# A change to a kernel

A Trainium2 kernel in raw Bass. Each change is traced through the code before it is run; then its result is given, and at the end why.

## The inputs

From the reference program:

~~~python
kernel_name = 'mk_seq_postln_d1_jaxref_r8_7b13cb'
~~~

The reference program's inputs, by name, type and shape:

~~~text
L0_attn_hidden_states: float32 [4, 512, 512]
L0_attn_Wq: float32 [512, 512]
L0_attn_Wk: float32 [128, 512]
L0_attn_Wv: float32 [128, 512]
L0_attn_Wo: float32 [512, 512]
L0_ffn_w1: float32 [1792, 512]
L0_ffn_mean_w1: float32 [1792, 512]
L0_ffn_w2: float32 [512, 1792]
L0_ffn_mean_w2: float32 [512, 1792]
L0_ffn_w3: float32 [1792, 512]
L0_ffn_mean_w3: float32 [1792, 512]
~~~

## The kernel

This version passes the check below. Parts that the changes do not touch are left out, as marked.

~~~python
from contextlib import ExitStack
import numpy as np
import concourse.bass as bass
from concourse import mybir
F32 = mybir.dt.float32
F32R = mybir.dt.float32r
BF16 = mybir.dt.bfloat16
ALU = mybir.AluOpType
ACT = mybir.ActivationFunctionType
AX_X = mybir.AxisListType.X
P = 128
B, S, D = 4, 512, 512
NH, NKV, HD = 32, 8, 16
GH = NH // NKV
F = 1792
KT = D // P
QT = S // P
NT = F // P
# ... lines 19 to 24 stand in the diff
U1 = [(0, 0, 4), (1, 0, 2), (1, 2, 2)] + [(t, h, 1) for t in (2, 3) for h in range(GH)]
U2 = [(t, h, 1) for t in (0, 1) for h in range(GH)] + [(2, 0, 2), (2, 2, 2), (3, 0, 4)]
NU = len(U1)
LAST2 = [max(n for n, u in enumerate(U2) if u[0] == t) for t in range(QT)]
LAG = 2
NCO = NT
V_TILE, K_TILE = 5, 4
PROJECT = {0: (V_TILE, "cur"), 1: (2, "cur"), 2: (3, "cur"), 4: (0, "nxt"), 5: (K_TILE, "nxt"), 6: (1, "nxt")}
PROJECT_AT = (3, 5, 7, 9)
# ... lines 34 to 39 stand in the diff
X_LOAD = (0, 6)
FIRST_CO = (6, 10)
ROPE_AT = (9, 10)
ADD_AT, STAT_AT, MAX_AT, DEN_AT = 1, 3, 3, 2
ADD_LAST, STAT_LAST, MAX_LAST = 4, 5, 5
MAX_TURN, MAX_TURN_LAST = 3, 4
TURN_AT, TURN_COPY = 9, 1
ROPE_LAST = 0
TURN = {1: 0, 3: 1}
ROPES = {1: 3, 2: 4, 4: 5, 5: 6, 6: 7}
SPLIT_X = {(2, 10): (0, 1), (4, 0): (2,), (4, 1): (3,)}
FIRST = ((K_TILE, 0), (0, 1), (1, 2))
N_ROPE = 5
OUT_STEP = 4
NORM_EARLY = (2, 4)
WEIGHT_LOAD, WEIGHT_DIFF = 4, 6
SIGN_AT = {(7, 2): 0, (7, 5): 1, (7, 8): 2}
WEIGHT_AT = {(0, 0): 0, (0, 4): 1, (1, 0): 2}
GATE_AT = (1, 2, 3, 5, 6, 7, 8, 9)
TURN_AT_B = ((3, 5, 7, 9), (2, 4, 6, 8), (2, 4, 6, 8))
VECTOR_TURNS = (1, 3, 4, 5, 6, 7, 9, 11)
def uses(prev, cur, nxt):
    have, order = {"prev": prev, "cur": cur, "nxt": nxt}, []
    for st in range(NKV):
# ... lines 64 to 67 left out
        if st in PROJECT and have[PROJECT[st][1]]:
            order.append(("project", st))
        if st in TURN and cur:
# ... lines 71 to 76 left out
class Section:
# ... lines 78 to 92 left out
    def behind(self, st, lag):
        g = st - lag
        if g >= 0:
            return (self.b * NKV + g, g) if self.cur else None
        return (self.b * NKV + g, g + NKV) if self.prev else None
    def tile(self, st, lag):
        g = self.behind(st, lag)
# ... lines 100 to 112 left out
BANKS_P1, BANKS_P2, BANK_O, BANK_G = (0, 1), (2, 3, 5), 4, 6
# ... lines 114 to 117 left out
def layer(nc, xt, x, wqkv, wo, wall, cos, sin, ident, identf, mask, out):
    with ExitStack() as top:
        def sem(name):
            return top.enter_context(nc.semaphore(name))
        wq_in = [sem(f"wq_in{i}") for i in range(KT)]
        raw_in = sem("raw_in")
# ... lines 124 to 137 left out
        added = sem("added")
        hi_out = sem("hi_out")
        rest = sem("rest")
        mid_out = sem("mid_out")
        lo_out = sem("lo_out")
        q_in = [[sem(f"q_in{i}_{part}") for part in range(3)] for i in range(4)]
        k_kept = [sem(f"k_kept{part}") for part in range(3)]
        k_in = [sem(f"k_in{i}") for i in range(2)]
        p1_done = sem("p1_done")
        p1_free = sem("p1_free")
        max_split = sem("max_split")
        max_part = sem("max_part")
# ... lines 150 to 155 stand in the diff
        den_in = sem("den_in")
        den_inv = sem("den_inv")
        inv_kept = sem("inv_kept")
        inv_in = sem("inv_in")
        o_norm = sem("o_norm")
        o_high = sem("o_high")
        o_split = sem("o_split")
        co_in = [sem(f"co_in{i}") for i in range(2)]
        co_diff = sem("co_diff")
        co_abs = sem("co_abs")
        var_out = sem("var_out")
        std_out = sem("std_out")
# ... lines 168 to 193 left out
        PS = top.enter_context(nc.psum_tensor("PS", [P, 8, 512], F32))
# ... lines 195 to 213 left out
        inv_dram = nc.dram_tensor("inv_dram", (KT, 2 * GH, S), F32, kind="Internal").ap()
        k_dram = nc.dram_tensor("k_dram", (3, HD, NKV, S), BF16, kind="Internal").ap()
        with ExitStack() as ctx:
            def sb(name, shape, dt):
                return ctx.enter_context(nc.sbuf_tensor(name, shape, dt))
            NC = NH * HD + 2 * NKV * HD
            NM = 3 * GH * QT
            woH, woL = sb("woH", [P, KT, D], F32R), sb("woL", [P, KT, D], F32R)
            idb, mkw = sb("idb", [P, P], BF16), sb("mkw", [P, S], BF16)
            mk = mkw[:, S - P:S]
            Oe = sb("Oe", [P, S], F32)
            Oc = sb("Oc", [P, KT, S], F32)
            den, inv = sb("den", [P, 2 * GH * S // P], F32), sb("inv", [P, 2 * GH * S // P], F32)
            Inv = sb("Inv", [P, S], F32)
            OH, OL = sb("OH", [P, KT, S], F32R), sb("OL", [P, KT, S], F32R)
            negM = sb("negM", [P, 2, GH, QT], F32)
            mp_all = sb("mp", [P, P], BF16)
            mp = mp_all[:, 0:NM].rearrange("p (a h t) -> p a h t", a=3, h=GH)
            mT = sb("mT", [NM, P], BF16)
            with ExitStack() as first:
                def sb1(name, shape, dt):
                    return first.enter_context(nc.sbuf_tensor(name, shape, dt))
                wqH, wqL = sb1("wqH", [P, KT, NC], F32R), sb1("wqL", [P, KT, NC], F32R)
                xH, xL = sb1("xH", [P, KT, S], F32R), sb1("xL", [P, KT, S], F32R)
                xraw = sb1("xraw", [P, 2, S], F32)
                cs, sn = sb1("cs", [P, S], F32), sb1("sn", [P, S], F32)
                vT = sb1("vT", [P, S], F32)
                masked = sb1("masked", [P, 3, S], BF16)
                rp = sb1("rp", [P, 2, S], F32)
                parts = sb1("parts", [P, 3, S], BF16)
# ... lines 244 to 249 stand in the diff
                WH.append(sb(f"WH{i}", [P, 3, 512], F32R))
                WL.append(sb(f"WL{i}", [P, 3, 512], F32R))
            weight_buffers(0)
            XH, XL = sb("XH", [P, B, KT, S], F32R), sb("XL", [P, B, KT, S], F32R)
            weight_buffers(1)
            sg = sb("sg", [P, 2, S], F32)
            hH, hL = sb("hH", [P, 2, S], F32R), sb("hL", [P, 2, S], F32R)
            hb, hf = sb("hb", [P, S], F32), sb("hf", [P, S], F32)
            raw = Qs[:].rearrange("p h s -> p (h s)").bitcast(F32)
            Q0 = NH * S // 2 - KT * (NC + D)
            raw_q = raw[:, Q0:Q0 + KT * NC].rearrange("p (k n) -> p k n", k=KT)
            raw_o = Oc
            Pt, at_ = [], 0
            for t in range(QT):
                w = S - P * t
                Pt.append(Pt_all[:, at_:at_ + GH * w].rearrange("p (h w) -> p h w", h=GH))
                at_ += GH * w
            def first_x(k):
                return xraw[:, k] if k < 2 else rp[:, k - 2]
            def first_parts(n):
                return masked if n == 1 else parts
# ... lines 271 to 273 left out
            def part_free(eng, ps, b, part):
                tile, times = before(ps, b)
                if tile == K_TILE:
                    eng.wait_ge(k_kept[part], times * 16)
                else:
                    eng.wait_ge(q_in[tile][part], times * 16 * Q_PARTS.count(part))
            def g_bank(parity):
                return PS[:, BANK_G + parity, :]
# ... lines 282 to 287 left out
            with nc.Block() as block:
                @block.sync
                def _(sp):
                    for k in range(KT):
                        sp.dma_start(first_x(k), xt[0, :, k, :]).then_inc(x0_in[k], 16)
                        sp.dma_start(raw_q[:, k], wqkv[:, k]).then_inc(wq_in[k], 16)
                    for dst, src in ((cs[:], cos), (sn[:], sin), (idb[:], ident), (mk, mask), (idf[:], identf)):
                        sp.dma_start(dst, src).then_inc(raw_in, 16)
                    sp.dma_start(raw_o[:], wo).then_inc(wo_in, 16)
                    def load(i, par):
                        for t in range(3):
                            sp.dma_start(Wr[par][:, t], wall[t, i]).then_inc(w_in[par], 16)
                    def load_xt(b, k):
                        hold(sp, xsplit, b * KT + k - 1, passed)
                        sp.dma_start(xraw[:, k % 2, :], xt[b, :, k, :]).then_inc(xt_in[k % 2], 16)
                    def stack_q(i, r, part, done):
                        hold(sp, done, r + 1, passed)
# ... lines 305 to 311 stand in the diff
                        sp.dma_start(k_dram[part], parts[:, part, :]).then_inc(k_kept[part], 16)
                    def stack_k(b, half):
                        for part in range(3):
# ... lines 315 to 328 stand in the diff
                                stack_k(b, 0)
                        else:
                            stack_q(tile, r, part, done)
                    def keep_inverse(t):
                        if t:
                            hold(sp, den_inv, t[0] + 1, passed)
                            sp.dma_start(inv_dram[t[1]], inv[:]).then_inc(inv_kept, 16)
                    def spread(t):
                        if t:
                            hold(sp, o_norm, t[0] + 1, passed)
                            hold(sp, inv_kept, t[0] * 16 + 16, passed)
                            sp.dma_start(Inv[:], inv_dram[t[1]].unsqueeze(1).broadcast_to([2 * GH, HD, S])
                                         ).then_inc(inv_in, 16)
                    def gather(g):
# ... lines 343 to 345 left out
                        for h in range(GH):
                            row = HD * (GH * (g[1] % 2) + h)
                            sp.dma_start(Oc[row:row + HD, g[1] // 2, :], Oe[2 * HD * h:2 * HD * h + HD, :]).then_inc(o_kept, 16)
                    def section(sec):
                        b = sec.b
                        for st in range(NKV):
# ... lines 352 to 354 left out
                            if st == 2 and sec.cur and sec.prev:
                                hold(sp, p2_done, b * NKV * NU, passed)
# ... lines 357 to 365 left out
                            if mine and ps in (4, 5, 6):
                                last = {4: 1, 5: 3, 6: 3}[ps]
                                hold(sp, p2_done, (b * NKV + last + 1) * NU, passed)
                            if mine and ps in (1, 2) and sec.prev:
                                last = {1: 5, 2: 7}[ps]
                                hold(sp, p2_done, (b * NKV + last + 1 - NKV) * NU, passed)
# ... lines 372 to 374 left out
                            g = sec.behind(st, 3)
                            if g:
# ... lines 377 to 379 left out
                                half = 64 * (g[1] % 2)
                                sp.dma_start(den[half:half + 64, :], Oe[HD:P:2 * HD, :].rearrange("h (c x) -> h c x", x=den.shape[1])
# ... lines 382 to 395 left out
                    for tile, r in FIRST:
                        for part in range(3):
                            if r != 1 or part == 0:
                                stacks(tile, 0, r, part)
# ... lines 400 to 412 left out
                @block.gpsimd
                def _(pool):
# ... lines 415 to 419 left out
                    def split_max(g):
                        m = negM[:, g[1] % 2]
                        hold(pool, max_in, g[0] * 16 + 16, passed)
                        hold(pool, p1_free, g[0] * NU + NU + 2, passed)
# ... lines 424 to 428 left out
                        pool.wait_ge(max_part, g[0] * 3 + 3)
                        pool.tensor_tensor(mp[:, 2], m, mp[:, 1], ALU.subtract).then_inc(max_split, 1)
                    def rope_add(r, n):
                        pool.wait_ge(g_free, n + 3)
                        pool.tensor_tensor(rp[:, 0], rp[:, 0], rp[:, 1], ALU.add).then_inc(added, 1)
                    def remainder(r):
                        pool.wait_ge(hi_out, r + 1)
                        pool.tensor_tensor(rp[:, 1], rp[:, 0], parts[:, 0], ALU.subtract).then_inc(rest, 1)
                    def low(r):
                        pool.wait_ge(mid_out, r + 1)
                        pool.tensor_tensor(parts[:, 2], rp[:, 1], parts[:, 1], ALU.subtract).then_inc(lo_out, 1)
                    def split_x(b, k):
# ... lines 441 to 446 stand in the diff
                        o = Oc[:, t[1], :]
                        pool.tensor_tensor(o, o, Inv[:], ALU.mult).then_inc(o_norm, 1)
                    def diff(b, c):
                        pool.wait_ge(co_in[c % 2], (b * (NCO // 2) + c // 2 + 1) * 16)
                        pool.tensor_tensor(co[:, c % 2, 0], co[:, c % 2, 0], co[:, c % 2, 1],
                                           ALU.subtract).then_inc(co_diff, 1)
                    def section(sec):
                        b = sec.b
                        for st in range(NKV):
                            ps = st - 1 if st else 7
                            mine = ps in ROPES and sec.has(PROJECT[ps][1])
                            r = ROPES.get(ps, 0) + b * N_ROPE
                            if sec.behind(st, 1):
                                split_max(sec.behind(st, 1))
                            if not sec.prev and st == 0:
                                for k in range(KT):
                                    pool.wait_ge(wo_high, k + 1)
                                    pool.tensor_tensor(woL[:, k], raw_o[:, k], woH[:, k].bitcast(F32), ALU.subtract
                                                       ).then_inc(wo_split, 1)
                            if sec.nxt and st in (3, 4):
                                split_x(b + 1, 2 * st - 6)
                                split_x(b + 1, 2 * st - 5)
                            if mine:
# ... lines 470 to 475 stand in the diff
                            if t and st in NORM_EARLY:
                                normalise(t)
# ... lines 478 to 483 stand in the diff
                                normalise(t)
                            t = split_tile(sec, st)
                            if t:
# ... lines 487 to 492 stand in the diff
                                weight_diff(0, 1)
                        if sec.prev:
                            pool.wait_ge(var_out, b)
                            pool.tensor_tensor(rs[:], sd[:], expo[:], ALU.pow).then_inc(std_out, 1)
                            pool.wait_ge(std_out, b)
                            pool.tensor_tensor(shift[:], mean[:], rs[:], ALU.mult).then_inc(shift_out, 1)
                    for k in range(KT):
                        split_x(0, k)
                    sections(Run(pool, section))
                    with pool.Fori(1, PAIRS) as it:
                        weight_diff(it, 0)
# ... lines 504 to 510 left out
                    for b in range(B):
# ... lines 512 to 514 left out
                        pool.tensor_tensor(shift[:], mean[:], rs[:], ALU.mult).then_inc(shift2_out, 1)
                        if b == 0:
                            low_h(2)
                @block.scalar
                def _(act):
# ... lines 520 to 522 left out
                    def sigmoid(n, par):
                        act.wait_ge(gu_done, n * 2 + 1)
                        act.wait_ge(h_out, n + 1)
                        act.activation(sg[:, par], PS[:, 2 * par, :], ACT.Sigmoid).then_inc(sig_out, 1)
# ... lines 527 to 532 left out
                    def pair(it, first, last):
                        for u in range(UNITS):
                            i, b = u // B, u % B
                            if not (last and u == UNITS - 1) and not (first and u == 0):
                                sigmoid(it * UNITS + u + 1, (u + 1) % 2)
                            if last and it * UNITS + u + 1 in SHARED:
# ... lines 539 to 543 left out
                            if b < 3 and not (last and i == 1) and not (first and i == 0):
                                sign(it * 6 + 3 * i + 3, (i + 1) % 2, b)
                            if last and i == 1:
                                for done in {0: (), B - 1: (B - 2, B - 1)}.get(b, (b - 1,)):
                                    std(done)
                    def turned_high(n):
                        act.wait_ge(t_done, n + 1)
                        act.activation(XH[:, n // KT, n % KT, :], PS[:, turn_bank(n), :], ACT.Copy).then_inc(t_high, 1)
# ... lines 552 to 554 left out
                    def high(r, to=parts, ro=rp):
                        act.wait_ge(added, r + 1)
                        act.activation(to[:, 0], ro[:, 0], ACT.Copy).then_inc(hi_out, 1)
                    def middle(r, to=parts, ro=rp):
                        act.wait_ge(rest, r + 1)
                        act.activation(to[:, 1], ro[:, 1], ACT.Copy).then_inc(mid_out, 1)
                    def exp_unit(g, n):
                        t, h, m = U2[n]
                        w = S - P * t
                        act.wait_ge(p2_done, g[0] * NU + n + 1)
                        if h == 0 and t % 2 == 0:
                            act.wait_ge(pv_done, g[0] * 2 + t // 2 + 1)
                        act.activation(Pt[t][:, h:h + m, :],
                                       PS[:, BANKS_P2[(g[0] * NU + n) % 3], 0:m * w].rearrange("p (m w) -> p m w", m=m),
                                       ACT.Exp, scale=SCALE).then_inc(exped, 1)
                    def o_copy(g):
# ... lines 571 to 574 left out
                        act.activation(Oe[:], PS[:, BANK_O, :], ACT.Copy).then_inc(o_out, 1)
# ... lines 576 to 585 left out
                    def section(sec):
                        b = sec.b
                        for st in range(NKV):
# ... lines 589 to 591 left out
                            g = sec.behind(st, LAG)
# ... lines 593 to 598 left out
                            for n in range(NU):
# ... lines 600 to 612 left out
                                if n == (MAX_SEND_LAST if st == NKV - 1 else MAX_SEND) and sec.use("max", st):
                                    act.wait_ge(g_free, sec.use("max", st)[0] + 3)
                                    h = GH * sec.behind(st, 1)[1]
                                    act.dma_start(Qs[ROWS:ROWS + 3, h:h + GH, :], mT[:]).then_inc(max_in, 16)
                                if n == O_COPY and sec.behind(st, 3):
                                    o_copy(sec.behind(st, 3))
# ... lines 619 to 643 left out
                    for k in range(KT):
                        act.wait_ge(x0_in[k], 16)
                        act.activation(xH[:, k], first_x(k), ACT.Copy).then_inc(xhigh, 1)
                        act.wait_ge(wq_in[k], 16)
                        act.activation(wqH[:, k], raw_q[:, k], ACT.Copy).then_inc(wq_high, 1)
                    for n, (tile, r) in enumerate(FIRST):
                        if n == 2:
                            act.wait_ge(k_in[0], 96)
                        high(r, first_parts(n), first_rope(n))
                        middle(r, first_parts(n), first_rope(n))
                        if n == 1:
                            for part, done in ((1, mid_out), (2, lo_out)):
# ... lines 656 to 662 stand in the diff
                    with act.Fori(1, PAIRS - 1) as it:
                        pair(it, False, False)
                    pair(PAIRS - 1, False, True)
                @block.vector
                def _(dve):
                    flinks = [0, 0]
                    def flink(ins):
                        ins.then_inc(fchain, 1)
                        flinks[1] += 1
                        return flinks[0] + flinks[1]
                    def weights(n3, par, t):
                        dve.wait_ge(w_sign, n3 + t + 1)
                        w = Wr[par][:, t]
                        a = flink(dve.scalar_tensor_tensor(out=w[:, 0], in0=w[:, 0], scalar=coef[:, t:t + 1],
                                                          in1=w[:, 1], op0=ALU.mult, op1=ALU.add))
# ... lines 678 to 682 left out
                    def silu(n, par):
                        dve.wait_ge(sig_out, n + 1)
                        a = flink(dve.tensor_tensor(hb[:], PS[:, 2 * par, :], sg[:, par], ALU.mult))
                        dve.wait_ge(fchain, a)
                        dve.wait_ge(gu_done, n * 2 + 2)
                        if isinstance(n, int) and n in SHARED:
                            dve.wait_ge(h_out, n + 2)
                            dve.tensor_tensor(hf[:], PS[:, 2 * par + 1, :], hb[:], ALU.mult).then_inc(hf_out, 1)
                            return
                        a = flink(dve.tensor_tensor(hf[:], PS[:, 2 * par + 1, :], hb[:], ALU.mult))
# ... lines 693 to 696 left out
                    def accumulate(n, b):
                        for t in range(QT):
# ... lines 699 to 701 left out
                            dve.tensor_tensor(yt, PS[:, BANK_Y + t, :], yt, ALU.add).then_inc(y_free, 1)
                    def norm(n, b):
# ... lines 704 to 712 left out
                        dve.tensor_scalar(mean[:], mv[:, :, 0], -1.0, None, ALU.mult)
                        dve.tensor_scalar(sd[:], mv[:, :, 1], EPS, None, ALU.add).then_inc(var2_out, 1)
                        if b == B - 1:
                            dve.wait_ge(std2_out, b + 1)
                            for t in (2, 3):
                                yt = y[:, b * QT + t, :]
                                dve.tensor_scalar(yt, yt, mv[:, t, 0:1], rs[:, t:t + 1], ALU.subtract,
                                                  ALU.mult).then_inc(normed_late, 1)
                    def pair(it, first, last):
                        if not first:
                            flinks[:] = [(it - 1) * FCH_PAIR + FCH_START, 0]
                        for u in range(UNITS):
# ... lines 725 to 731 left out
                            if not (last and u == UNITS - 1) and not (first and u < 2):
# ... lines 733 to 738 left out
                            elif b < 3 and not (last and i == 1) and not (first and i == 0):
# ... lines 740 to 743 left out
                            if last and i == 1:
                                norm(n, b)
                        assert first or last or flinks[1] == FCH_PAIR
# ... lines 747 to 749 left out
                    def turned_low(n):
                        if n in VECTOR_TURNS:
                            dve.wait_ge(t_done, n + 1)
                            dve.tensor_copy(XH[:, n // KT, n % KT, :], PS[:, turn_bank(n), :]).then_inc(t_copied, 1)
# ... lines 754 to 756 left out
                        dve.tensor_tensor(XL[:, n // KT, n % KT, :], PS[:, turn_bank(n), :],
                                          XH[:, n // KT, n % KT, :].bitcast(F32), ALU.subtract).then_inc(t_out, 1)
                    def coefficients():
                        dve.wait_ge(co_abs, 3 * NCO + 2)
                        flink(dve.tensor_reduce(csum[:, 0:3], asum[:], AX_X, ALU.add))
                    def means(use):
                        dve.wait_ge(g_done, use[0] + 1)
                        dve.tensor_scalar(coef[:, 0:3], g_bank(use[1])[:, 0:3], 1.0 / (F * D), None, ALU.mult).then_inc(g_free, 1)
# ... lines 765 to 773 left out
                    def rope_products(r, use, i):
                        ps, half = g_bank(use[1]), P // 2
                        if i == 0:
# ... lines 777 to 779 left out
                            dve.tensor_tensor(rp[:, 0], ps, cs[:], ALU.mult)
                        elif i == 1:
                            dve.tensor_tensor(rp[0:half, 1], ps[half:P, :], sn[0:half, :], ALU.mult)
                        else:
                            dve.tensor_tensor(rp[half:P, 1], ps[0:half, :], sn[half:P, :], ALU.mult).then_inc(g_free, 1)
                    def maxima(g, n):
                        t, h, m = U1[n]
                        w = P * (t + 1)
                        dve.wait_ge(p1_done, g[0] * NU + n + 1)
                        for i in range(m):
                            bank = PS[:, BANKS_P1[(g[0] * NU + n) % 2], i * w:(i + 1) * w]
                            least = dve.tensor_tensor_reduce(masked[:, (g[0] * NU + n) % 2, i * w:(i + 1) * w], bank,
                                                             mkw[:, S - w:S], -1.0, -MASKED,
                                                             ALU.add, ALU.min, negM[:, g[1] % 2, h + i, t:t + 1])
# ... lines 794 to 798 left out
                    def turn_copy(half, use):
                        dve.wait_ge(g_done, use[0] + 1)
                        dve.tensor_copy(V[:, :, 4 * half:4 * half + 4, 0:HD],
                                        g_bank(use[1])[:, 0:2 * P].rearrange("p (t h d) -> p t h d", t=QT, d=HD)
                                        ).then_inc(g_free, 1)
                    def add_out(b, t, use):
# ... lines 805 to 808 left out
                        dve.tensor_tensor(yt, g_bank(use[1]), yt, ALU.add).then_inc(g_free, 1)
                    def statistics(b, t, use):
# ... lines 811 to 815 left out
                        if t == QT - 1:
                            dve.wait_ge(chain, a)
                            dve.tensor_scalar(mean[:], mv[:, :, 0], -1.0, None, ALU.mult)
                            dve.tensor_scalar(sd[:], mv[:, :, 1], EPS, None, ALU.add).then_inc(var_out, 1)
                    def first_product(n, i):
                        ps, ro, half = g_bank(n % 2), first_rope(n), P // 2
                        if i == 0:
# ... lines 823 to 825 left out
                            dve.tensor_tensor(ro[:, 0], ps, cs[:], ALU.mult)
                        elif i == 1:
                            dve.tensor_tensor(ro[0:half, 1], ps[half:P, :], sn[0:half, :], ALU.mult)
                        else:
                            dve.tensor_tensor(ro[half:P, 1], ps[0:half, :], sn[half:P, :], ALU.mult).then_inc(g_free, 1)
                    def first_add(n):
                        ro = first_rope(n)
                        dve.wait_ge(g_free, n + 3)
                        dve.tensor_tensor(ro[:, 0], ro[:, 0], ro[:, 1], ALU.add).then_inc(added, 1)
                    def first_rest(n):
                        ro, to = first_rope(n), first_parts(n)
                        dve.wait_ge(hi_out, n + 1)
                        dve.tensor_tensor(ro[:, 1], ro[:, 0], to[:, 0], ALU.subtract).then_inc(rest, 1)
                    def first_low(n):
                        ro, to = first_rope(n), first_parts(n)
# ... lines 841 to 859 left out
                    def section(sec):
# ... lines 861 to 866 left out
                        for st in range(NKV):
# ... lines 868 to 875 left out
                            for n in range(NU):
# ... lines 877 to 884 left out
                                at = {ADD_AT: (st - 1, 0), STAT_AT: (st - 1, 1)}
                                if st == NKV - 1:
                                    at[ADD_LAST], at[STAT_LAST] = (st, 0), (st, 1)
                                if n in at and sec.use("out", at[n][0]):
                                    of = at[n][0]
                                    (add_out, statistics)[at[n][1]](b - 1, of - OUT_STEP, sec.use("out", of))
                                    if not sec.cur and n == STAT_AT and of < OUT_STEP + 2:
                                        weights(3, 1, of - OUT_STEP)
                                if n == (MAX_LAST if st == NKV - 1 else MAX_AT) and sec.use("max", st):
                                    max_copy(sec.behind(st, 1), sec.use("max", st))
                                if n == DEN_AT and t:
# ... lines 896 to 911 left out
                            if st == NKV - 1 and sec.prev:
                                dve.wait_ge(std_out, b)
                                for t in (2, 3):
                                    yt = y[:, (b - 1) * QT + t, :]
                                    dve.tensor_scalar(yt, yt, mv[:, t, 0:1], rs[:, t:t + 1], ALU.subtract,
                                                      ALU.mult).then_inc(x1_out, 1)
                        assert not full or links[1] == CH_SECTION
                    dve.memset(V[:], 1.0).then_inc(ready0, 1)
                    dve.memset(Ks[:], 1.0).then_inc(ready0, 1)
                    dve.memset(mp_all[:], 0.0).then_inc(ready0, 1)
                    dve.memset(expo[:], -0.5)
                    dve.memset(onesf[:], 1.0).then_inc(ready0, 1)
                    dve.memset(mkw[:, 0:S - P], 0.0)
                    for ring in (g_free, pv_done, co_abs, h_out):
                        dve.sem_inc(ring, 2)
                    for ring, free in ((p1_free, 2), (exped, 3), (o_out, 1), (o_norm, 1), (o_kept, 64), (max_in, 16), (o_split, 4),
                                       (y_free, 16)):
                        dve.sem_inc(ring, free)
                    for k in range(KT):
                        dve.wait_ge(wq_high, k + 1)
                        dve.tensor_tensor(wqL[:, k], raw_q[:, k], wqH[:, k].bitcast(F32), ALU.subtract).then_inc(wsplit, 1)
                    dve.wait_ge(raw_in, 5 * 16)
# ... lines 934 to 939 stand in the diff
                        pair(it, False, False)
                    pair(PAIRS - 1, False, True)
                @block.tensor
                def _(pe):
                    def three(dst, stH, stL, moH, moL, k, n):
                        pe.matmul(dst, stH, moH, start=(k == 0), stop=False)
                        pe.matmul(dst, stH, moL, start=False, stop=False)
                        return pe.matmul(dst, stL, moH, start=False, stop=(k == n - 1))
                    def gate_up(n, n3, par, wpar, b):
                        pe.wait_ge(h_out, n + 1)
                        for t in range(2):
                            pe.wait_ge(w_out, n3 + t + 1)
                            for k in range(KT):
                                c = slice(P * k, P * (k + 1))
                                m = three(PS[:, 2 * par + t, :], WH[wpar][:, t, c], WL[wpar][:, t, c],
                                          XH[:, b, k, :], XL[:, b, k, :], k, KT)
                            m.then_inc(gu_done, 1)
                    def down(n, n3, par, wpar):
                        pe.wait_ge(h_out, n + 3)
                        pe.wait_ge(w_out, n3 + 3)
                        for t in range(QT):
# ... lines 961 to 964 left out
                            three(PS[:, BANK_Y + t, :], hH[:, par, c], hL[:, par, c], WH[wpar][:, 2], WL[wpar][:, 2],
# ... lines 966 to 977 left out
                    def pair(it, last):
                        for u in range(UNITS):
# ... lines 980 to 982 left out
                            elif not last:
                                gate_up(n + 1, it * 6 + 6, 0, 0, 0)
                            down(n, it * 6 + 3 * i, u % 2, i)
                    def turn_x1(n):
                        k, b = n % KT, n // KT
                        for t in range(QT):
                            m = pe.transpose(PS[:, turn_bank(n), P * t:P * (t + 1)], y[:, b * QT + t, P * k:P * (k + 1)],
# ... lines 990 to 995 left out
                    def turn_last(half):
                        if half == 0:
                            pe.wait_ge(h_out, 5)
                            pe.wait_ge(x1_out, B * QT)
                        for n in range((B - 1) * KT + 2 * half, (B - 1) * KT + 2 * half + 2):
                            if half:
                                pe.wait_ge(t_out, n - 1)
                            turn_x1(n)
                    def first_gate(i):
# ... lines 1005 to 1011 left out
                        m = three(PS[:, t, :], WH[0][:, t, c], WL[0][:, t, c], XH[:, 0, k, :], XL[:, 0, k, :], k, KT)
                        if k == KT - 1:
                            m.then_inc(gu_done, 1)
                    def begin_ffn():
                        pe.wait_ge(t_out, (B - 1) * KT)
                        pe.wait_ge(exped, B * NKV * NU + 3)
# ... lines 1018 to 1027 left out
                    def turn(half, use, v_use):
                        hold(pe, g_free, use[0] + 1, passed)
                        hold(pe, g_free, v_use + 3, passed)
                        rows = slice(64 * half, 64 * half + 64)
# ... lines 1032 to 1035 left out
                    def pass1(g, n):
                        t, h0, m = U1[n]
                        w = P * (t + 1)
                        bank = PS[:, BANKS_P1[(g[0] * NU + n) % 2], :]
                        pe.wait_ge(p1_free, g[0] * NU + n + 1)
                        for i in range(m):
                            last = pe.matmul(bank[:, i * w:(i + 1) * w], Qs[0:ROWS, GH * g[1] + h0 + i, P * t:P * (t + 1)],
                                             Ks[0:ROWS, g[1], 0:w], start=True, stop=True)
                        last.then_inc(p1_done, 1)
                    def max_transpose(g, use):
                        pe.wait_ge(max_split, g[0] + 1)
                        pe.wait_ge(g_free, use[0] + 1)
                        pe.transpose(g_bank(use[1]).bitcast(BF16)[:, 0:P], mp_all[:], idb[:]).then_inc(g_done, 1)
                    def pass2(g, n):
                        t, h0, m = U2[n]
                        w = S - P * t
                        bank = PS[:, BANKS_P2[(g[0] * NU + n) % 3], :]
                        pe.wait_ge(exped, g[0] * NU + n + 1)
# ... lines 1054 to 1068 stand in the diff
                                                 tile_position=(0, 32 * h))
                        last.then_inc(pv_done, 1)
                    def project_out(b, t, use, k):
                        if k == 0:
                            pe.wait_ge(g_free, use[0] + 1)
                            if t == 0:
                                pe.wait_ge(wo_split, KT)
                        pe.wait_ge(o_split, b * KT + k + 5)
                        c = slice(P * t, P * (t + 1))
                        m = three(g_bank(use[1]), OH[:, k, c], OL[:, k, c], woH[:, k], woL[:, k], k, KT)
                        if k == KT - 1:
                            m.then_inc(g_done, 1)
                    def section(sec):
                        b = sec.b
                        for st in range(NKV):
                            if sec.cur:
                                if st % 2 == 0:
                                    for part in range(3):
                                        pe.wait_ge(q_in[st // 2][part], (b + 1) * 16 * Q_PARTS.count(part))
                                if st == 0:
                                    pe.wait_ge(k_in[0], (b + 1) * 96)
                                elif st == 4 and sec.prev:
                                    pe.wait_ge(k_in[1], b * 96)
                            g2, g3 = sec.behind(st, LAG), sec.behind(st, LAG + 1)
                            g1 = (b * NKV + st, st) if sec.cur else None
                            up, out_use = sec.use("project", st), sec.use("out", st)
                            for n in range(NU):
# ... lines 1096 to 1104 left out
                                if not sec.cur and (st, n) in TURN_X1:
                                    m = TURN_X1[st, n]
                                    if m == 0:
                                        pe.wait_ge(p1_free, B * NKV * NU + 2)
# ... lines 1109 to 1112 left out
                                if n == NU - 1 and sec.use("coef", st):
# ... lines 1114 to 1124 left out
                                    turn(TURN[st], sec.use("turn", st), v_use)
                                if out_use:
                                    for k in (OUT_LAST if st == NKV - 1 else OUT_AT).get(n, ()):
                                        project_out(b - 1, st - OUT_STEP, out_use, k)
                                if n == (MAX_TURN_LAST if st == NKV - 1 else MAX_TURN) and sec.use("max", st):
                                    max_transpose(sec.behind(st, 1), sec.use("max", st))
                            if not sec.cur and st == 2:
                                begin_ffn()
                    pe.wait_ge(ready0, 4)
                    for k in range(KT):
                        pe.wait_ge(wsplit, k + 1)
                        for n in range(2):
# ... lines 1137 to 1142 stand in the diff
                    with pe.Fori(1, PAIRS - 1) as it:
                        pair(it, False)
                    pair(PAIRS - 1, True)
def lay_out(a):
    x = a["L0_attn_hidden_states"]
    xt = x.transpose(0, 2, 1).reshape(B, KT, P, S).transpose(0, 2, 1, 3)
    xn = x.reshape(B, QT, P, D).transpose(0, 2, 1, 3)
    wq = a["L0_attn_Wq"].reshape(QT, 8, HD, D).transpose(0, 2, 1, 3).reshape(NH * HD, D)
    wk = a["L0_attn_Wk"].reshape(NKV, HD, D).transpose(1, 0, 2).reshape(NKV * HD, D)
    w = np.concatenate([wq, wk, a["L0_attn_Wv"]], axis=0)
    wqkv = w.T.reshape(KT, P, -1).transpose(1, 0, 2)
    wo = a["L0_attn_Wo"].T.reshape(KT, P, D).transpose(1, 0, 2)
# ... lines 1155 to 1159 left out
    wall = np.stack([np.stack([f(a[f"L0_ffn_{n}"]), f(a[f"L0_ffn_mean_{n}"])], axis=2) for f, n in pairs])
    return {"xt": xt, "x": xn, "wqkv": wqkv, "wo": wo, "wall": wall}
def constants():
    inv = (1.0 / 10000.0 ** (np.arange(0, HD, 2, dtype=np.float32) / HD)).astype(np.float32)
    ang = np.outer(np.arange(S, dtype=np.float32), inv).astype(np.float32)
    rows = np.repeat(ang.T, 8, axis=0)
    cos = np.concatenate([np.cos(rows), np.cos(rows)], axis=0)
    sin = np.concatenate([-np.sin(rows), np.sin(rows)], axis=0)
    return {"cos": cos.astype(np.float32), "sin": sin.astype(np.float32),
            "ident": np.eye(P, dtype=np.float32).astype(mybir.dt.np(BF16)), "identf": np.eye(P, dtype=np.float32),
            "mask": np.where(np.tri(P, dtype=bool), np.float32(0), np.float32(MASKED)).astype(mybir.dt.np(BF16))}
_ORDER = ("xt", "x", "wqkv", "wo", "wall", "cos", "sin", "ident", "identf", "mask")
def kernel(**inputs):
    from concourse import bacc
    from concourse.bass_utils import run_bass_kernel_spmd
    arrays = {**lay_out({k: np.asarray(v) for k, v in inputs.items()}), **constants()}
    arrays = {k: np.ascontiguousarray(arrays[k]) for k in _ORDER}
# ... lines 1177 to 1181 left out
    return r.results[0]["out"].transpose(0, 2, 1, 3).reshape(B, S, D)
~~~

## The check

Each version is built for the chip and then run in the instruction-level simulator with its race detector on. The run must end, and the outputs must be finite and agree with the reference within bounds. A version can fail by a data race, a semaphore race, a deadlock, NaN or inf, wrong values, a read of memory that it has not written, or a refusal by the build. The simulator fills memory that was never written with NaN and refuses most reads of bytes that still belong to an earlier tile.

## Change 1, to the kernel above

~~~diff
--- before.py
+++ after.py
@@ -19,6 +19,7 @@
 SCALE = float(HD) ** -0.5
 EPS = 1e-5
 MASKED = -3.0e38
+LEAST = float(np.float32(MASKED).astype(mybir.dt.np(BF16)))
 ROWS = 6 * HD
 Q_PARTS = (0, 0, 1, 1, 0, 2)
 K_PARTS = (0, 1, 0, 1, 2, 0)
@@ -34,6 +35,7 @@
 OUT_AT = {5: (0,), 7: (1,), 10: (2, 3)}
 OUT_LAST = {2: (0, 1), 4: (2, 3)}
 PV_LATE, PV_EARLY = 1, 10
+POOL_MASKS = (0,)
 O_COPY, O_HIGH, R_HIGH, R_MID = 6, 7, 3, 7
 ABS_AT = (8, 10)
 CO_LOAD, MAX_SEND, MAX_SEND_LAST = (0, 9), 5, 7
@@ -150,6 +152,9 @@
         max_in = sem("max_in")
         p2_done = sem("p2_done")
         exped = sem("exped")
+        keep_done = sem("keep_done")
+        keep_in = sem("keep_in")
+        cut_out = [sem(f"cut_out{i}") for i in range(QT)]
         pv_done = sem("pv_done")
         o_out = sem("o_out")
         o_kept = sem("o_kept")
@@ -244,6 +249,7 @@
                 Qs, Ks = sb1("Qs", [P, NH, S], BF16), sb1("Ks", [P, NKV, S], BF16)
                 Pt_all = sb1("Pt", [P, GH * sum(S - P * t for t in range(QT))], F32)
                 V = sb1("V", [P, QT, NKV, 2 * HD], F32)
+                keep = sb1("keep", [P, P], F32)
             Wr, WH, WL = [], [], []
             def weight_buffers(i):
                 Wr.append(sb(f"Wr{i}", [P, 3, 2, 512], F32))
@@ -305,7 +311,7 @@
                         for n in range(6):
                             if Q_PARTS[n] == part:
                                 src = first_parts(r) if isinstance(r, int) and r < len(FIRST) else parts
-                                sp.dma_start(Qs[HD * n:HD * (n + 1), 8 * i:8 * i + 8, :],
+                                sp.dma_start(Qs[n:ROWS:6, 8 * i:8 * i + 8, :],
                                              src[:, part, :]).then_inc(q_in[i][part], 16)
                     def keep_k(r, part, done):
                         hold(sp, done, r + 1, passed)
@@ -315,14 +321,14 @@
                             hold(sp, k_kept[part], b * 16, passed)
                         h = slice(4 * half, 4 * half + 4)
                         for n in range(6):
-                            sp.dma_start(Ks[HD * n:HD * (n + 1), h, :], k_dram[K_PARTS[n], :, h, :]).then_inc(k_in[half], 16)
+                            sp.dma_start(Ks[n:ROWS:6, h, :], k_dram[K_PARTS[n], :, h, :]).then_inc(k_in[half], 16)
                     def stacks(tile, b, r, part):
                         done = (hi_out, mid_out, lo_out)[part]
                         if tile == K_TILE and isinstance(r, int) and r == 0:
                             sp.wait_ge(done, 1)
                             for n in range(6):
                                 if K_PARTS[n] == part:
-                                    sp.dma_start(Ks[HD * n:HD * (n + 1), :, :], parts[:, part, :]).then_inc(k_in[0], 16)
+                                    sp.dma_start(Ks[n:ROWS:6, :, :], parts[:, part, :]).then_inc(k_in[0], 16)
                         elif tile == K_TILE:
                             keep_k(r, part, done)
                             if part == 2:
@@ -441,6 +447,13 @@
                         pool.wait_ge(xhigh, b * KT + k + 1)
                         pool.tensor_tensor(xL[:, k], xraw[:, k % 2] if b else first_x(k), xH[:, k].bitcast(F32), ALU.subtract
                                            ).then_inc(xsplit, 1)
+                    def cut(g, t):
+                        if g and t in POOL_MASKS:
+                            pool.wait_ge(exped, g[0] * NU + LAST2[t] + 4)
+                            if g[0] == 0:
+                                pool.wait_ge(keep_in, 1)
+                            block = Pt[t][:, :, 0:P]
+                            pool.tensor_tensor(block, block, keep[:].unsqueeze(1).broadcast_to([P, GH, P]), ALU.min).then_inc(cut_out[t], 1)
                     def normalise(t):
                         pool.wait_ge(o_kept, t[0] * 128 + 192)
                         pool.wait_ge(inv_in, t[0] * 16 + 16)
@@ -470,6 +483,7 @@
                                 rope_add(r, sec.use("project", ps)[0])
                             if mine:
                                 remainder(r)
+                            cut(sec.behind(st, LAG), 0)
                             if sec.nxt and st:
                                 diff(b, 2 * st - 2)
                             t = sec.tile(st, 5)
@@ -478,6 +492,7 @@
                             if mine:
                                 part_free(pool, ps, b, 2)
                                 low(r)
+                            cut(sec.behind(st, LAG), 1)
                             if sec.nxt and st:
                                 diff(b, 2 * st - 1)
                             if t and st not in NORM_EARLY:
@@ -487,6 +502,7 @@
                                 pool.wait_ge(o_high, t[0] + 1)
                                 pool.tensor_tensor(OL[:, t[1]], Oc[:, t[1]], OH[:, t[1]].bitcast(F32), ALU.subtract
                                                    ).then_inc(o_split, 1)
+                            cut(sec.behind(st, LAG), 2)
                             if sec.cur and not sec.nxt and st == WEIGHT_DIFF:
                                 weight_diff(0, 0)
                             if not sec.cur and st == 4:
@@ -656,7 +672,7 @@
                                 act.wait_ge(done, n + 1)
                                 for m in range(6):
                                     if Q_PARTS[m] == part:
-                                        act.dma_start(Qs[HD * m:HD * (m + 1), 0:8, :], first_parts(n)[:, part, :]
+                                        act.dma_start(Qs[m:ROWS:6, 0:8, :], first_parts(n)[:, part, :]
                                                       ).then_inc(q_in[0][part], 16)
                     sections(Run(act, section))
                     pair(0, True, False)
@@ -934,6 +950,8 @@
                     dve.wait_ge(wsplit, KT)
                     dve.wait_ge(xsplit, KT)
                     first_tiles()
+                    dve.wait_ge(keep_done, 1)
+                    dve.tensor_scalar(keep[:], PS[:, BANK_O, 0:P], 1.0, -LEAST, ALU.mult, ALU.add).then_inc(keep_in, 1)
                     sections(Run(dve, section))
                     pair(0, True, False)
                     with dve.Fori(1, PAIRS - 1) as it:
@@ -1054,15 +1072,18 @@
                         if n == 0:
                             pe.wait_ge(max_in, g[0] * 16 + 32)
                         for i in range(m):
-                            pe.matmul(bank[:, i * w:(i + 1) * w], Ks[0:ROWS + 3, g[1], P * t:P * (t + 1)],
-                                      Qs[0:ROWS + 3, GH * g[1] + h0 + i, P * t:S], start=True, stop=False)
-                            last = pe.matmul(bank[:, i * w:i * w + P], mk, idb[:], start=False, stop=True)
+                            last = pe.matmul(bank[:, i * w:(i + 1) * w], Ks[0:ROWS + 3, g[1], P * t:P * (t + 1)],
+                                      Qs[0:ROWS + 3, GH * g[1] + h0 + i, P * t:S], start=True, stop=t in POOL_MASKS)
+                            if t not in POOL_MASKS:
+                                last = pe.matmul(bank[:, i * w:i * w + P], mk, idb[:], start=False, stop=True)
                         last.then_inc(p2_done, 1)
                     def pv(g, pair):
                         if pair == 0:
                             pe.wait_ge(o_out, g[0] + 1)
                         pe.wait_ge(exped, g[0] * NU + LAST2[2 * pair + 1] + 4)
                         for t in (2 * pair, 2 * pair + 1):
+                            if t in POOL_MASKS:
+                                pe.wait_ge(cut_out[t], g[0] + 1)
                             for h in range(GH):
                                 last = pe.matmul(PS[32 * h:32 * (h + 1), BANK_O, P * t:S], V[:, t, g[1], :],
                                                  Pt[t][:, h, :], start=(t == 0), stop=(t == QT - 1),
@@ -1137,6 +1158,8 @@
                             project(0, FIRST[n][0], (n, n % 2), k)
                     for k in range(KT):
                         project(0, FIRST[2][0], (2, 0), k)
+                    pe.wait_ge(raw_in, 5 * 16)
+                    pe.matmul(PS[:, BANK_O, 0:P], mk, idb[:], start=True, stop=True).then_inc(keep_done, 1)
                     sections(Run(pe, section))
                     pe.wait_ge(o_out, B * NKV + 1)
                     first_pair()
~~~

### Trace

1. The hunks, in order.
 - `LEAST`: `MASKED` rounded to BF16. `POOL_MASKS = (0,)`.
 - Semaphores `keep_done`, `keep_in`, `cut_out[0..3]`.
 - `keep` [P, P] F32, last buffer of the `first` stack.
 - `stack_q`, `stack_k`, the first K stack and the ACT copy of the first Q tile: rows `HD*n:HD*(n+1)` become `n:ROWS:6` in `Qs`/`Ks`.
 - Pool `cut(g, t)`: in-place min on `Pt[t][:, :, 0:P]`, called at three places per step.
 - DVE: `keep` is made from `PS[:, BANK_O, 0:P]` after `first_tiles()`.
 - `pass2`: no mask matmul for t = 0, `stop=True` on the score matmul. `pv`: waits on `cut_out[t]`.
 - PE: one matmul `mk`, `idb` into `BANK_O` before the sections.

2. Row layout. `n:96:6` for n = 0..5 gives 16 rows each: n=0 is 0, 6, …, 90 and n=5 is 5, …, 95. Together they cover 0..95 once. Element j of part n sits at row 6j+n in both `Qs` and `Ks`, and all four writers changed. `pass1` and `pass2` contract over `0:ROWS`, so the products are the same set in another order. Rows 96..98 (`Qs[ROWS:ROWS+3]` and the ones from `dve.memset(Ks[:], 1.0)`) are untouched. Shapes stay 16 × 8 × S from [128, S] in the `Qs` copies and the first K stack.

3. Is a partition step of 6 legal? These are DMAs. The Trainium skill's DMA page warns about later dims stepping partitions; here only dim 0 does. Could two unordered DMAs now overlap? They interleave on disjoint partitions (SP sends part 0 of r = 1, ACT parts 1 and 2), so no byte is shared. How finely the detector compares strided rows is not printed; by bytes there is no conflict. Semaphore counts per DMA are unchanged: 16 per part copy, 96 for K.

4. `raw_q` aliases `Qs`: Q0 = 8192 − 4·(768+512) = 3072 F32 words, that is 6144 BF16, starting at head 12. The first tile writes heads 0..7 as before, so the alias is not newly touched.

5. The mask values. The matmul gives out[m, n] = mk[n, m], which is 0 for key m ≤ query n, else BF16(−3e38) = `LEAST`. DVE computes x·1.0 + (−`LEAST`): about 3e38 where allowed, exactly 0 where masked, because `LEAST` used the same rounding. min(exp, keep) leaves allowed values (nonnegative) and puts 0 elsewhere. `Pt[t]` is [key in tile t, h, query from P·t], so columns 0:P are the diagonal block. Orientation is right.

6. Could the unmasked exp be harmful? The subtracted max covers allowed keys only, so a forbidden score can exceed it. An exponent over about 88 would give inf, and min(inf, 0) = 0 removes it before `pv`. With HD = 16 and SCALE = 0.25 such a gap would need a raw difference over 350; the drawn inputs are not printed, so this is a small remaining risk.

7. `BANK_O` at the start. PE waits `raw_in` 80, which is all five loads, so `mk` and `idb` have landed; the DVE memset of `mkw[:, 0:S - P]` is other columns. The matmul has `start=True`. DVE waits `keep_done` 1. Can the first `pv` overwrite the bank while DVE reads? `o_out` starts at 1 and would let it. But t = 0 is in pair 0, and `pe.wait_ge(cut_out[t], g[0] + 1)` precedes its first matmul; the first `cut` waited `keep_in`. The read is ordered by that chain. DVE waits only after its first tiles and PE issues after its third projection, so there is no cycle.

8. `cut` reads. `exped` starts at 3, NU = 11, LAST2[0] = 3: the wait is 11g+7, so units 0..3 of group g are done, precisely the four heads of t = 0. For g = 0 it is 7; for a middle g = 10, 117; for g = 31, 348. `cut_out[0]` goes 1..32, one per group, and `pv` waits g+1. Only Pool raises it.

9. Next overwrite: ACT's `exp_unit(g+1, 0)` waits `pv_done` at 2(g+1)+1, ring start 2, so `pv(g, 0)` is complete, and that followed `cut(g)`. Pool write, PE read, ACT write are chained.

10. First and last trips. First section: `behind(st, 2)` is None at st = 0, 1 and (0, 0) at st = 2, where `if g[0] == 0` takes the `keep_in` wait. Drain section: st = 0, 1 give groups 30, 31, later None. Total 32 cuts. If a middle section's b is a loop value, the comparison should not be true; `Run` and `sections` are left out.

11. Deadlock. Pool at step st now waits for exp unit 3 of group st−2, produced in step st. Before `cut`, Pool needs `split_max(st-1)`, rope work on project st−1, `hi_out` (ACT at R_HIGH 3) and, at st = 3 and 4 with `sec.nxt`, `split_x`. None needs a PE action after `pv(st-2, 0)`. PE's exact `pv` places are left out; PV_EARLY = 10 fits after unit 3.
 After `cut`: ACT's `middle` at 7 waits `rest`, which precedes `cut`. `normalise` at st = 4 comes after `cut`; the tile it serves is wanted by `project_out` k = 3 at n = 10, past unit 3 on PE and ACT. `low` at st = 2 feeds `q_in[2]`, wanted at st = 4. `diff` feeds ABS_AT 8 and 10. No cycle shows.

12. `pass2` t = 0: every unit has m = 1, `start=True, stop=True`, and `last` is the score matmul carrying `p2_done`. Other tiles still end with the mask matmul. `cut` for t = 1, 2 returns without instructions, and `pv` waits only for t = 0, so `cut_out[1..3]` are idle.

13. Operands: Pool tensor_tensor has SBUF operands only, F32, [128, 4, 128] with a step-0 middle dim on `keep`; output equals in0 elementwise. Here each Q7 core uses its own partitions, and no other printed Pool instruction touches `Pt` or `keep`, so `cut` needs no further wait on Pool's other work. DVE's `keep` reads one PSUM input and writes F32 SBUF.

14. Space and aliasing. `first` was 126976 bytes, now 127488. The buffers that reuse it total 131072: two weight sets 49152, XH+XL 65536, sg 4096, hH+hL 8192, hb+hf 4096. The peak does not rise. `keep` lies at 126976..127488, which is the start of `hb`; previously `hb` had no predecessor. Who orders DVE's `silu` write of `hb` after the last Pool read? `cut(31)` → `cut_out` → `pv(31, 0)` on PE → first gate → `gu_done` → `sigmoid` → `sig_out` → `silu`. PE matmuls complete in program order by the Trainium skill's TensorE page, so the chain holds. `WH1` lies over `Pt[0]` and is first written by `weights(3, 1, 0)` at st = 5 of the drain section, also after that chain.

15. Weighing. No fault was found. The riskiest new access is the use of `BANK_O` and `Pt[0]` by a third engine; `pe.wait_ge(cut_out[t], g[0] + 1)` closes both. Remaining doubts are the unseen `sections`, the detector's treatment of interleaved rows, and an overflow in exp. The forecast is a pass.

Verdict before the run: it passes the check (chance of passing: 80 in 100).

### Result

The version was refused by the build.

~~~text
AssertionError: tensor_tensor on nc.gpsimd: min with in0 dt.float32, in1 dt.float32 and out dt.float32 has no Pool-engine datapath: with a floating-point out the Pool engine runs only pow, or add, subtract and mult on floating-point inputs (neuron-cc: NCC_IBIR766 "the Pool engine only supports pow/add/subtract/mult for float TensorTensor", or NCC_IXCG966 / NCC_IXCG083 when in0 is a 32- or 64-bit integer); use nc.vector.tensor_tensor
  line 517, in _: sections(Run(pool, section))
  line 289, in sections: run.section(Section(0, False, True, True))
  line 486, in section: cut(sec.behind(st, LAG), 0)
  line 456, in cut: pool.tensor_tensor(block, block, keep[:].unsqueeze(1).broadcast_to([P, GH, P]), ALU.min).then_inc(cut_out[t], 1)
~~~

## Trying a fix

The message says that the Pool engine has no datapath for `min` with float32 operands; it allows only pow, add, subtract and mult there. The call is the added `cut`, reached from `cut(sec.behind(st, LAG), 0)`, whose `block`, `keep` and output are all F32. Step 13 looked at operand shapes and memories, not at the operation. The bound in `keep`, about 3e38 or 0, works only with a minimum. A repair has to supply a permitted Pool operation and a matching `keep`: `mult` by 1 on allowed places and by 0 on masked ones. The PSUM source is 0 or the BF16 value of `MASKED`; adding 1.0 and taking `max` with 0.0 on Vector gives exactly 1 or 0. Moving the minimum to Vector would abandon the Pool masking and add waits between left-out lines. No other printed Pool `tensor_tensor` uses a forbidden operation.

~~~diff
--- before.py
+++ after.py
@@ -20,5 +20,4 @@
 EPS = 1e-5
 MASKED = -3.0e38
-LEAST = float(np.float32(MASKED).astype(mybir.dt.np(BF16)))
 ROWS = 6 * HD
 Q_PARTS = (0, 0, 1, 1, 0, 2)
@@ -454,5 +453,5 @@
                                 pool.wait_ge(keep_in, 1)
                             block = Pt[t][:, :, 0:P]
-                            pool.tensor_tensor(block, block, keep[:].unsqueeze(1).broadcast_to([P, GH, P]), ALU.min).then_inc(cut_out[t], 1)
+                            pool.tensor_tensor(block, block, keep[:].unsqueeze(1).broadcast_to([P, GH, P]), ALU.mult).then_inc(cut_out[t], 1)
                     def normalise(t):
                         pool.wait_ge(o_kept, t[0] * 128 + 192)
@@ -952,5 +951,5 @@
                     first_tiles()
                     dve.wait_ge(keep_done, 1)
-                    dve.tensor_scalar(keep[:], PS[:, BANK_O, 0:P], 1.0, -LEAST, ALU.mult, ALU.add).then_inc(keep_in, 1)
+                    dve.tensor_scalar(keep[:], PS[:, BANK_O, 0:P], 1.0, 0.0, ALU.add, ALU.max).then_inc(keep_in, 1)
                     sections(Run(dve, section))
                     pair(0, True, False)
~~~

`mult` on F32 is in the message's permitted list, and multiplying by exact 1 or 0 gives the masked block. Buffers, semaphores and counts stay as they were. The new risk is an exponential that overflows at a forbidden place: inf times 0 is NaN, where the minimum gave 0. That needs a scaled gap near 88, unlikely for usual inputs. The left-out scheduling lines may hide a deadlock or race that the build error came before. A pass is likely. Chance of passing: 77 in 100.

The patched version produced NaN or inf.

~~~text
NonfiniteError: dt.float32@PS_set+1024:[[4096, 128], [1, 512]]_acted has 110 nonfinite elements, 0.1678466796875%
~~~

### A second try, on top of the first

The first fault is gone: the build accepts `mult`. The run now shows a fault that the refusal hid. The named view begins at element 1024 of `PS`, which is bank 2, the first of `BANKS_P2`, and is 512 wide, as a t = 0 unit of `pass2` is. Its activated result has 110 nonfinite elements of 65536, so `exp_unit` fails before Pool masks anything. Change 1 skips the `mk` matmul for t = 0, while the subtracted maximum still covers allowed keys only, so forbidden scores can lie far above it and `Exp` overflows. Step 6 called that a small risk, harmless after `min`; the check refuses it at the activation. A repair has to bound scores before `Exp`. `Relu` of the negated score, then `Exp` with the scale negated, caps them at 0 and leaves allowed ones, up to rounding. Scalar does both, joined by a semaphore.

~~~diff
--- before.py
+++ after.py
@@ -154,4 +154,5 @@
         keep_done = sem("keep_done")
         keep_in = sem("keep_in")
+        capped = sem("capped")
         cut_out = [sem(f"cut_out{i}") for i in range(QT)]
         pv_done = sem("pv_done")
@@ -580,7 +581,12 @@
                         if h == 0 and t % 2 == 0:
                             act.wait_ge(pv_done, g[0] * 2 + t // 2 + 1)
-                        act.activation(Pt[t][:, h:h + m, :],
-                                       PS[:, BANKS_P2[(g[0] * NU + n) % 3], 0:m * w].rearrange("p (m w) -> p m w", m=m),
-                                       ACT.Exp, scale=SCALE).then_inc(exped, 1)
+                        to = Pt[t][:, h:h + m, :]
+                        score = PS[:, BANKS_P2[(g[0] * NU + n) % 3], 0:m * w].rearrange("p (m w) -> p m w", m=m)
+                        if t in POOL_MASKS:
+                            act.activation(to, score, ACT.Relu, scale=-1.0).then_inc(capped, 1)
+                            act.wait_ge(capped, g[0] * GH + n + 1)
+                            act.activation(to, to, ACT.Exp, scale=-SCALE).then_inc(exped, 1)
+                        else:
+                            act.activation(to, score, ACT.Exp, scale=SCALE).then_inc(exped, 1)
                     def o_copy(g):
                         act.wait_ge(pv_done, g[0] * 2 + 4)
~~~

Every exponential for t = 0 is now at most 1, so `mult` by 0 gives 0. The units of t = 0 are n = 0..3, so `capped` rises four times a group and `g[0] * GH + n + 1` matches it. `exped` still rises once per unit, after the score is read, and `pv_done` is waited before the first write. No wait on another engine is added. Left-out lines and an ordering fault not yet reached remain the risks; the cap itself looks sound. Chance of passing: 80 in 100.

The patched version passed the check.

The run confirms that the build accepts the float `mult`, and that with the cap the t = 0 scores give finite exponentials and outputs that agree; the patched version was not run on a chip. For the check it cures both faults and keeps the masking on Pool. It adds one activation per unit for t = 0: Scalar now runs two over the full width. The message of the second run does not give the group, so the second try's "before Pool masks anything" is not shown: Pool may already have masked earlier groups. The first try's "unlikely for usual inputs" was wrong for the drawn inputs. No other printed place needs mending, but `g[0] * GH + n + 1` fits only `POOL_MASKS = (0,)`.

## Why change 1 failed

The first rule is the build's: a Pool `tensor_tensor` with a floating-point output takes only a few arithmetic operations, and minimum is not among them. Before the change Pool ran only permitted ones.

A second rule decided the run of the first try: the exponential must itself be finite, since the check refuses it at the activation, and a later product with 0 would turn inf into NaN. Before the change the `mk` matmul added `MASKED` to every forbidden score in PSUM, so `Exp` met only a large negative number there. The row maximum alone is no bound on keys that it does not cover.

On a chip. The build refuses this version, so no program exists and nothing reaches a chip.

On a chip. The build refuses this version, so no program exists and nothing reaches a chip.

The trace in hindsight. Step 13 missed the fault that the build reports. It set out to check "Operands: Pool tensor_tensor has SBUF operands only, F32, [128, 4, 128]" and checked memory, dtype, shape and the step-0 dim, but never the operation. The printed code gave a hint, not proof: every other printed Pool `tensor_tensor` uses `ALU.subtract`, `ALU.add`, `ALU.mult` or `ALU.pow`.

Step 6 named the second fault and then waved it away as "a small remaining risk". The drawn inputs do reach such gaps, and "min(inf, 0) = 0 removes it before `pv`" looked only at the value after masking, while the check objects to the activation's own result.

Step 15 ranked the use of `BANK_O` and `Pt[0]` as the riskiest access. It listed the overflow among its doubts but not the legality of the operation, and its "No fault was found" and the forecast of a pass were false. The waits of steps 7, 8 and 9 and the row layout of step 2 stand in the patched version, which passed.

To carry over. When a change gives Pool a floating-point `tensor_tensor`, check the ALU operation as well as memory, dtype and shape: by the build's message a float min is refused there. When it moves a mask from before an exponential to after it, ask what still bounds the masked scores; if the maximum leaves them out, it does not bound them, and something else has to.
